# A change to a kernel

A Trainium2 kernel in raw Bass for eight cores. Each change is traced through the code before it is run; then its result is given, and at the end why.

## The inputs

The reference program's inputs, by name, type and shape, before any split over the cores:

~~~text
L0_attn_x: float32 [8, 512, 256]
L0_attn_norm_w: float32 [256]
L0_attn_norm_b: float32 [256]
L0_attn_in_w: float32 [256, 1024]
L0_attn_in_b: float32 [1024]
L0_attn_conv_w: float32 [512, 4]
L0_attn_conv_b: float32 [512]
L0_attn_bc_w: float32 [512, 32]
L0_attn_bc_b: float32 [32]
L0_attn_dtr_w: float32 [512, 16]
L0_attn_dtr_b: float32 [16]
L0_attn_dt_w: float32 [16, 512]
L0_attn_dt_b: float32 [512]
L0_attn_out_w: float32 [512, 256]
L0_attn_out_b: float32 [256]
L0_ffn_wqkv: float32 [2, 256, 1536]
L0_ffn_q_scale: float32 [2, 64]
L0_ffn_k_scale: float32 [2, 64]
L0_ffn_wo: float32 [2, 512, 256]
L0_ffn_ln_g: float32 [2, 256]
L0_ffn_ln_b: float32 [2, 256]
L0_ffn_w1: float32 [2, 256, 1364]
L0_ffn_b1: float32 [2, 1364]
L0_ffn_w2: float32 [2, 682, 256]
L0_ffn_b2: float32 [2, 256]
L1_attn_Wq: float32 [256, 1024]
L1_attn_Wk: float32 [256, 1024]
L1_attn_Wv: float32 [256, 1024]
L1_attn_Wf: float32 [256, 1024]
L1_attn_Wb: float32 [256, 16]
L1_attn_A_log: float32 [16]
L1_attn_dt_bias: float32 [1024]
L1_attn_Wg: float32 [256, 1024]
L1_attn_bg: float32 [1024]
L1_attn_Wo: float32 [1024, 256]
L1_attn_norm_w: float32 [64]
L1_ffn_W1: float32 [1024, 256]
L1_ffn_W2: float32 [256, 1024]
L1_ffn_ln_g: float32 [256]
L1_ffn_ln_b: float32 [256]
L1_ffn_router_W: float32 [128, 256]
L1_ffn_router_b: float32 [128]
L1_ffn_raw_U: float32 [128, 256]
L1_ffn_raw_V: float32 [128, 256]
L1_ffn_gamma: float32 [1, 1, 256]
~~~

## The kernel

This version passes the check below. Parts that the changes do not touch are left out, as marked.

~~~python
from contextlib import ExitStack
import numpy as np
import concourse.bass as bass
from concourse import mybir
F32 = mybir.dt.float32
BF16 = mybir.dt.bfloat16
ACT = mybir.ActivationFunctionType
ALU = mybir.AluOpType
AX = mybir.AxisListType.X
P = 128
CORES = 8
B, L, H = 1, 512, 256
NT = L // P
HC = H // P
# ... lines 15 to 17 left out
DEPTH, NH, DH, WIN = 2, 8, 64, 128
FI = NH * DH
FC = FI // P
HID = int(H * 4 * 2 / 3)
UC = -(-HID // P)
# ... lines 23 to 47 left out
    after = (i[None, :] > i[:, None]).astype(np.float32)
# ... lines 49 to 60 left out
class Banks:
# ... lines 62 to 64 left out
        for i, (key, engine) in enumerate(products):
# ... lines 66 to 72 left out
    def claim(self, pe, key):
        before = self.place[key] - len(self.banks)
        if before >= 0:
            pe.wait_ge(self.emptied_sem[self.by[before]], self.nth[before])
        return self.bank(key)
    def filled(self, eng, key):
        eng.wait_ge(self.filled_sem, self.place[key] + 1)
        return self.bank(key)
    def emptied(self, eng, key):
        i = self.place[key]
        eng.wait_ge(self.emptied_sem[self.by[i]], self.nth[i])
class Memory:
# ... lines 85 to 99 left out
    def over(self, homes, name, shape, dt=F32):
        for before, after in zip(homes, homes[1:]):
            assert self.home[before][1] == self.home[after][0], homes
# ... lines 103 to 144 left out
def block_products():
# ... lines 146 to 150 left out
    for g, (l, t) in enumerate(ATT):
# ... lines 152 to 163 left out
        out += [(("nT",) + ATT[g - 1], "act")] if g else []
        out += [(("wo", l, t), "dve")]
    out += hidden(1, 2) + [(("down", 1, 2), "dve"), (("nT", 1, 3), "act")] + hidden(1, 3) + [(("out", 1), "dve"), (("down", 1, 3), "dve")]
# ... lines 167 to 172 left out
def stage_one(nc, ctx, block, ps, mem, w, consts):
# ... lines 174 to 183 left out
    wo = [sb(f"wo{l}", [P, FC, H]) for l in range(DEPTH)]
    w1 = [sb(f"w1_{l}", [P, HC, 2 * HID]) for l in range(DEPTH)]
    w2 = [sb(f"w2_{l}", [P, UC, H]) for l in range(DEPTH)]
    out_w = sb("out_w", [P, IC, H])
# ... lines 188 to 201 left out
    zero_row = zeros[0:1, :]
    xf = sb("xf", [P, NT, H])
    xs = sb("xs", [P, NT, H])
# ... lines 205 to 216 left out
    nT = hid[:, NH * 2 * P + UC * P:].rearrange("p (c t) -> p c t", c=HC)
# ... lines 218 to 253 left out
    FB = Banks(block_products(), [ps[:, i, :] for i in range(FFN_BANKS)], sem("blk_filled"),
               {"act": sem("blk_act_emptied"), "dve": sem("blk_dve_emptied")})
# ... lines 256 to 260 left out
    shifted = [[sem(f"shifted_{l}_{t}") for t in range(NT)] for l in range(DEPTH)]
# ... lines 262 to 309 left out
    loads = {"x": [(xs[:], x_rows[0])], "ident": [(ident, const("ident"))]}
    for l in range(DEPTH):
        loads[f"qkv{l}"] = [(wqkv[l][:], wide(w["L0_ffn_wqkv"][l]))]
        loads[f"wo{l}"] = [(wo[l][:], wide(w["L0_ffn_wo"][l]))]
        loads[f"ffn{l}"] = [
            (w1[l][:], wide(w["L0_ffn_w1"][l])),
            (w2[l][:, 0:UC - 1], wide(w["L0_ffn_w2"][l, 0:(UC - 1) * P])),
            (w2[l][0:LAST, UC - 1], w["L0_ffn_w2"][l, (UC - 1) * P:HID]),
            (w2[l][LAST:LAST + 1, UC - 1], w["L0_ffn_b2"][l:l + 1]),
            (cols["ln_g"][:, l * HC:(l + 1) * HC], w["L0_ffn_ln_g"][l].rearrange("(c p) -> p c", p=P)),
            (cols["ln_b"][:, l * HC:(l + 1) * HC], w["L0_ffn_ln_b"][l].rearrange("(c p) -> p c", p=P)),
        ]
        for part in range(2):
            at, b1 = (2 * l + part) * UC, w["L0_ffn_b1"][l, part * HID:(part + 1) * HID]
            loads[f"ffn{l}"] += [
                (cols["b1"][:, at:at + UC - 1], b1[0:(UC - 1) * P].rearrange("(c p) -> p c", p=P)),
                (cols["b1"][0:LAST, at + UC - 1:at + UC], b1[(UC - 1) * P:HID].unsqueeze(1)),
            ]
    loads["window"] = [(window_table, const("window"))]
    loads["rope"] = [(rope_table, const("rope")), (scales[:, 0], w["L0_ffn_q_scale"].partition_broadcast(P)),
                     (scales[:, 1], w["L0_ffn_k_scale"].partition_broadcast(P))]
    loads["ssm_in"] = [(in_w[:], wide(w["L0_attn_in_w"])), columns("norm_w"), columns("norm_b"), columns("in_b")]
    loads["conv"] = [(conv_w[:], w["L0_attn_conv_w"].rearrange("(c p) k -> p c k", p=P)), columns("conv_b")]
    loads["ssm_rates"] = [
        (bcr_w[:, :, 0:NS], wide(w["L0_attn_bc_w"][:, 0:NS])),
        (bcr_w[:, :, 32:32 + NS], wide(w["L0_attn_bc_w"][:, NS:2 * NS])),
        (bcr_w[:, :, 64:64 + DTR], wide(w["L0_attn_dtr_w"])),
        (dt_w[:], w["L0_attn_dt_w"]), columns("dt_b"),
        (small_b[0:NS, :], w["L0_attn_bc_b"][0:NS].unsqueeze(1)),
        (small_b[32:32 + NS, :], w["L0_attn_bc_b"][NS:2 * NS].unsqueeze(1)),
        (small_b[64:64 + DTR, :], w["L0_attn_dtr_b"].unsqueeze(1)),
    ]
    loads["ssm_out"] = [(out_w[:], wide(w["L0_attn_out_w"])), (w2[1][LAST + 1:LAST + 2, UC - 1], w["L0_attn_out_b"].unsqueeze(0))]
    ORDER = ("x", "ident", "ssm_in", "conv", "qkv0", "rope", "window", "ssm_rates", "wo0", "ffn0", "qkv1", "wo1", "ffn1",
             "ssm_out")
    assert set(ORDER) == set(loads)
    loaded = {group: sem("loaded_" + group) for group in ORDER}
    def loads_done(eng, *groups):
        for group in groups:
            eng.wait_ge(loaded[group], 16 * len(loads[group]))
    def load_row(sp, n):
        if n >= 2:
            sp.wait_ge(bx_ready, 2 * (n - 1))
        sp.dma_start(brow[:, n % 2, :], rows_b[n].partition_broadcast(P)).then_inc(b_loaded[n % 2], 16)
    def rows_free(sp, point):
        j = HALF_AT.get(point)
        if j is not None and j % 2 and (j + 7) // 2 < NS:
            load_row(sp, (j + 7) // 2)
    def load_next(sp, group):
        for dst, src in later.loads[group]:
            sp.dma_start(dst, src).then_inc(later.loaded[group], 16)
    def out_bank(t):
        return (FB.bank(("out", 1)) if t // 2 else CB.bank(("out", 0)))[:, t % 2 * H:(t % 2 + 1) * H]
    @block.sync
    def _(sp):
        with nc.allow_non_contiguous_dma(reason="per-feature vectors as columns, once"):
            for group in ORDER:
                for dst, src in loads[group]:
                    sp.dma_start(dst, src).then_inc(loaded[group], 16)
            sp.wait_ge(memset_done, 1)
            for g, (l, t) in enumerate(ATT):
                if g == 0:
                    MB.emptied(sp, ("mean",))
                    sp.dma_start(rows_b, bcr[:, 0, :]).then_inc(b_stored, 16)
                    sp.wait_ge(b_stored, 16)
                    load_row(sp, 0)
                    load_row(sp, 1)
                if g == 1:
                    load_row(sp, 2)
                    load_row(sp, 3)
                if g == 3:
                    FB.filled(sp, ("v", 0, NT - 1))
                    MB.filled(sp, ("dt", IC - 1))
                    load_next(sp, "queries")
                if g == 6:
                    FB.filled(sp, ("down", 0, NT - 1))
                    load_next(sp, "setup")
                    load_next(sp, "hidden")
                if g == 7:
                    FB.filled(sp, ("v", 1, NT - 1))
# ... lines 390 to 403 stand in the diff
                sp.dma_start(xs[:, NT - 2 + i], x_rows[0][:, NT - 2 + i]).then_inc(x_again[1 + i], 16)
            FB.filled(sp, ("h", 1, NT - 1, HIDDEN_BANKS - 1))
            load_next(sp, "down")
    @block.tensor
    def _(pe):
        def mm(out, lhsT, rhs, first, last):
            return pe.matmul(out, lhsT, rhs, start=first, stop=last)
        def close(product, banks):
            product.then_inc(banks.filled_sem, 1)
        def turn(banks, key, source, n):
            bank = banks.claim(pe, key)
            for i in range(n):
                last = pe.transpose(bank[:, i * P:(i + 1) * P], source(i), ident)
            close(last, banks)
        def ssm_inputs():
            pe.wait_ge(opening["zn"], NT)
            for c in range(HC):
                turn(MB, ("zT", c), lambda t: zs[:, t, c * P:(c + 1) * P], NT)
            MB.emptied(pe, ("zT", HC - 1))
            loads_done(pe, "ssm_in")
            ssm_project("xb", 0)
        def ssm_project(name, first_chunk, chunks=range(IC)):
            for f in chunks:
                bank = MB.claim(pe, (name, f))
                at = (first_chunk + f) * P
                for c in range(HC):
                    last = mm(bank, in_w[:, c, at:at + P], zT[:, c, :], c == 0, c == HC - 1)
                close(last, MB)
        def ssm_rows():
            pe.wait_ge(xa_ready, IC)
            loads_done(pe, "ssm_rates")
            bank = FB.claim(pe, ("BCR",))
            for c in range(IC):
                last = mm(bank[0:64 + DTR, :], bcr_w[:, c, :], xa[:, c, :], c == 0, c == IC - 1)
            close(last, FB)
        def ssm_rates():
            pe.wait_ge(steps_ready, 1)
            for c in range(IC):
                bank = MB.claim(pe, ("dt", c))
                close(mm(bank, dt_w[:, c * P:(c + 1) * P], bcr[:, 2, :], True, True), MB)
        def ssm_mean():
            bank = MB.claim(pe, ("mean",))
            pe.wait_ge(dt_ready, IC)
            for c in range(IC):
                last = mm(bank[0:NS, :], mean_w[:], dt[:, c, :], c == 0, c == IC - 1)
            close(last, MB)
        def ssm_row(point):
            j = HALF_AT.get(point)
            if j is None or j % 2 == 0 and j or j == HALVES - 1:
                return
            n = (j + 1) // 2
            if n == 0:
                pe.wait_ge(c_split, 1)
            bank = CB.claim(pe, ("Crow", n))
            close(mm(bank, pick3[:, n:n + 1].to_broadcast([64 + NS, P]), bc3[:, 0, :], True, True), CB)
        def features(l, t):
            if l:
                FB.emptied(pe, ("down", l - 1, t))
            else:
                pe.wait_ge(opening["xn"], t + 1)
            rows = xf if l else xs
            turn(FB, ("hT", l, t), lambda c: rows[:, t, c * P:(c + 1) * P], HC)
        def project(l, t, names):
            FB.emptied(pe, ("hT", l, t))
            if t == 0:
                loads_done(pe, f"qkv{l}")
            for name in names:
                i = "qkv".index(name)
                bank = FB.claim(pe, (name, l, t))
                for c in range(HC):
                    last = mm(bank, hT[:, c * L + t * P:c * L + (t + 1) * P], wqkv[l][:, c, i * FI:(i + 1) * FI],
                              c == 0, c == HC - 1)
                close(last, FB)
        def turn_qk(l, t):
            g = l * NT + t
            for i, name in enumerate(("qT", "kT")):
                pe.wait_ge(qk_ready, g + 1)
                turn(FB, (name, l, t), lambda p: qk[:, i, p * P:(p + 1) * P], PAIRS)
        def scores(l, t):
            g = l * NT + t
# ... lines 484 to 530 left out
        def attend_out(l, t):
            bank = FB.claim(pe, ("wo", l, t))
            FB.emptied(pe, ("oT", l, t))
            if t == 0:
                loads_done(pe, f"wo{l}")
            for c in range(FC):
                last = mm(bank[:, 0:H], oT[:, c, :], wo[l][:, c, :], c == 0, c == FC - 1)
# ... lines 538 to 541 left out
        def ffn_in(l, t):
            pe.wait_ge(n_ready, l * NT + t + 1)
            turn(FB, ("nT", l, t), lambda c: xs[:, t, c * P:(c + 1) * P], HC)
        def ffn_hidden(l, t):
            if t == 0:
                loads_done(pe, f"ffn{l}")
            FB.emptied(pe, ("nT", l, t))
            for b in range(HIDDEN_BANKS):
                bank = FB.claim(pe, ("h", l, t, b)).rearrange("p (s i t) -> p s i t", s=2, i=2)
                for i in range(2):
                    f = 2 * b + i
                    m = P if f < UC - 1 else LAST
                    for side, at in enumerate((HID, 0)):
                        for c in range(HC):
                            last = mm(bank[0:m, side, i, :], w1[l][:, c, at + f * P:at + f * P + m], nT[:, c, :],
                                      c == 0, c == HC - 1)
                close(last, FB)
        def ffn_down(l, t):
            bank = FB.claim(pe, ("down", l, t))
            for f in range(UC):
# ... lines 562 to 564 left out
                last = mm(bank[:, 0:H], u[0:m, f, :], w2[l][0:m, f, :], f == 0, f == UC - 1)
# ... lines 566 to 627 left out
    def _(act):
# ... lines 629 to 693 left out
                i = n * IC + c
                if i == 0:
                    act.wait_ge(dt_ready, IC)
                    MB.emptied(act, ("mean",))
                if i >= 2:
                    act.wait_ge(scanned, i - 1)
                run(decay[:, i % 2, :], dt[:, c, :], ACT.Exp, scale=-(n + 1.0)).then_inc(decay_ready, 1)
        def decays(point):
            j = HALF_AT.get(point)
            if j is None:
                return
            if j == 0:
                write_decays(0)
            if j + 1 < HALVES:
                write_decays(j + 1)
        def features(l, t):
            src = FB.filled(act, ("hT", l, t))[:, 0:HC * P]
            free(run(hT_write[:, :, t * P:(t + 1) * P], split3(src, HC), ACT.Copy), FB)
        def square(l, t, i):
            g = l * NT + t
            bank = FB.filled(act, ("qk"[i], l, t))
            if g:
                act.wait_ge(rotated, g)
            run(sq[:, i, :], bank, ACT.Square).then_inc(sq_ready, 1)
        def values(l, t):
            free(run(vv[:, (l * NT + t) % 3, :], FB.filled(act, ("v", l, t)), ACT.Copy), FB)
        def turned_qk(l, t):
            for key, dst in ((("qT", l, t), qT[:]), (("kT", l, t), kT[:, (l * NT + t) % 2])):
                free(run(dst, split3(FB.filled(act, key), PAIRS), ACT.Copy), FB)
        def attention(l, t):
            g = l * NT + t
            lo = 0 if t else P
            def exps(p):
                act.wait_ge(smax_ready, g * PAIRS + p + 1)
                bank = split3(FB.filled(act, ("s", l, t, p)), 2)
                if g:
                    FB.filled(act, ("pT",) + ATT[g - 1] + (p,))
                for h in range(2):
                    last = run(sm[:, p, h, lo:2 * P], bank[:, h, lo:], ACT.Exp, bias=nmax[:, p, h:h + 1],
                               accum_out=rsum[:, p, h:h + 1])
                free(last, FB)
            def take(p):
                src = FB.filled(act, ("pT", l, t, p)).rearrange("p (h k q) -> p h k q", h=2, k=2)
                k = 0 if t else 1
                first, last = score_heads(p)
                free(run(pT[:, first:last + 1:2, k:2, :], src[:, :, k:2, :], ACT.Copy), FB)
            ahead = ATT[g + 1] if g + 1 < TILES else None
            if ahead and ahead[0]:
                features(*ahead)
            for p in range(PAIRS):
                exps(p)
            if ahead:
                square(*ahead, 0)
            take(0)
            take(1)
            if g == 0:
                rates()
            if ahead:
                values(*ahead)
            decays((l, t, "A"))
            take(2)
            if g:
                inverse_deviation(*ATT[g - 1])
            if ahead:
                square(*ahead, 1)
            take(3)
            widen_sums(g)
            decays((l, t, "B"))
            if behind(g):
                ffn_gates(*behind(g))
            tables.hold(ACT.Exp)
            if ahead:
                inverse_norms(g + 1)
            src = FB.filled(act, ("rb", l, t))
            if g:
                FB.filled(act, ("wo",) + ATT[g - 1])
            free(run(oT[:], split3(src, FC), ACT.Copy), FB)
            decays((l, t, "C"))
            if ahead:
                turned_qk(*ahead)
# ... lines 774 to 779 stand in the diff
                pairs = rsum[:, 2 * a:2 * a + 2, :].rearrange("p b i -> p i b")
                dst = rwide[:, 2 * a * P:2 * (a + 1) * P].rearrange("p (i b d) -> p i b d", i=2, b=2)
                last = run(dst, pairs.unsqueeze(3).to_broadcast([P, 2, 2, DH]), ACT.Copy)
            last.then_inc(rwide_ready, 1)
        def stage_two_norms():
            later.loads_done(act, "queries", "setup")
            run(later.squares, later.ubasis[:], ACT.Square, accum_out=later.unit[:, 0:1]).then_inc(later.prep["squares"], 1)
            act.wait_ge(later.prep["squares"], 1)
            run(later.squares, later.vbasis[:], ACT.Square, accum_out=later.unit[:, 1:2]).then_inc(later.prep["squares"], 1)
            run(later.rate[:], later.rate[:], ACT.Exp).then_inc(later.prep["rate_exp"], 1)
        def stage_two_decays(heads):
            act.wait_ge(later.prep["rates"], 1)
            for h in heads:
                last = run(later.decay_s[:, h, :], later.const("gap"), ACT.Exp, scale=later.rate[:, h:h + 1])
            last.then_inc(later.prep["decays"], 1)
        def stage_two_steps():
            rate = later.rate
            for j in range(LH // 2):
                run(later.decay_q[:, j, :], later.const("steps"), ACT.Exp, scale=rate[:, LH + j:LH + j + 1])
            run(later.decay_k[:], rate[:, 0:LH], ACT.Exp, scale=later.const("tail"))
            run(later.decay_all[:], rate[:, LH:], ACT.Exp, scale=float(P))
        def ffn_features(l, t):
            if t == 0:
                loads_done(act, f"ffn{l}")
            src = FB.filled(act, ("nT", l, t))
            for c in range(HC):
                at = l * HC + c
                last = run(nT[:, c, :], src[:, c * P:(c + 1) * P], ACT.Identity,
                           scale=cols["ln_g"][:, at:at + 1], bias=cols["ln_b"][:, at:at + 1])
            free(last, FB)
        def ffn_gates(l, t):
            g = l * NT + t
            tables.hold(ACT.Gelu)
            if g:
                FB.emptied(act, ("h",) + ATT[g - 1] + (HIDDEN_BANKS - 1,))
            for f in range(UC):
                m = P if f < UC - 1 else LAST
                at = (2 * l + 1) * UC + f
                src = FB.filled(act, ("h", l, t, f // 2)).rearrange("p (s i t) -> p s i t", s=2, i=2)
                run(gl[0:m, f, :], src[0:m, 0, f % 2, :], ACT.Gelu, bias=cols["b1"][0:m, at:at + 1]).then_inc(gelu_ready, 1)
        tables.hold(ACT.Exp)
        act.wait_ge(memset_done, 1)
        inverse_root(rstd[:], var[:], opening["var"], 1, rstd_ready)
        for t in range(NT):
            features(0, t)
        inverse_root(rstd[:], var[:], opening["var"], 2, rstd_ready)
        ssm_inputs()
        square(0, 0, 0)
        square(0, 0, 1)
        values(0, 0)
        conv_silus()
        inverse_norms(0)
        ssm_rows()
        gate_silus()
        tables.hold(ACT.Exp)
        turned_qk(0, 0)
        for l, t in ATT:
            attention(l, t)
        stage_two_norms()
        ffn_gates(1, 2)
        tables.hold(ACT.Exp)
        decays(("tail", 0))
        inverse_deviation(1, 3)
        ffn_features(1, 3)
        decays(("tail", 1))
        stage_two_decays(range(LH - UC))
        ffn_gates(1, 3)
        tables.hold(ACT.Exp)
        stage_two_steps()
        FB.emptied(act, ("h", 1, NT - 1, HIDDEN_BANKS - 1))
        stage_two_decays(range(LH - UC, LH))
    @block.vector
    def _(dve):
        chain = Chain(dve, dve_chain)
        norms = [0]
        def tt(out, a, b, op):
            return nc.vector.tensor_tensor(out, a, b, op)
        def norm_statistics(src, tiles, step, ready):
            cut = slice(tiles[0], tiles[-1] + 1)
            for t in tiles:
# ... lines 860 to 976 left out
        def attention(l, t):
# ... lines 978 to 1014 left out
            add_rows(("wo", l, t), t)
# ... lines 1016 to 1033 left out
        def add_rows(key, t):
            if key == ("wo", 0, 0):
                dve.wait_ge(xf_ready, 1)
            tt(xf[:, t, :], xf[:, t, :], FB.filled(dve, key)[:, 0:H], ALU.add)\
                .then_inc(FB.emptied_sem["dve"], 1)
        def norm_starts(l, t):
            dve.wait_ge(shifted[l][t], 16 * 3)
            norm_statistics(xs, [t], chain, var_ready)
        def norm_ends(l, t):
            dve.wait_ge(rstd_ready, 3 + l * NT + t)
            norm_rows(xs, xs, [t], n_ready)
# ... lines 1045 to 1069 left out
        opening_norm(xs, xs, opening["xn"], 1)
        loads_done(dve, "ident")
        dve.wait_ge(opening["xn"], NT)
        opening_norm(xs, zs, opening["zn"], 2)
# ... lines 1074 to 1102 left out
    def _(pool):
# ... lines 1104 to 1162 left out
        def add_x(i, tiles, key):
            pool.wait_ge(x_again[i], 16)
            FB.emptied(pool, key)
            nc.gpsimd.tensor_tensor(xf[:, tiles], xf[:, tiles], xs[:, tiles], ALU.add).then_inc(x_added, 1)
        pool.wait_ge(opening["xn"], NT)
        nc.gpsimd.tensor_copy(xf[:], xs[:]).then_inc(xf_ready, 1)
# ... lines 1169 to 1182 left out
        add_x(2, slice(3, 4), ("wo", 1, 3))
# ... lines 1184 to 1186 left out
    def add_last(dve, t):
# ... lines 1188 to 1192 left out
        added = nc.vector.tensor_tensor(xf[:, t, :], xf[:, t, :], out_bank(t), ALU.add)
# ... lines 1194 to 1201 left out
    before = Tensors()
    before.banks = [CB.bank(("Crow", NS - 1)), decay[:, 0, :], decay[:, 1, :], FB.bank(("h", 1, NT - 1, 2)),
                    FB.bank(("h", 1, NT - 1, 1)), CB.bank(("out", 0)), FB.bank(("down", 1, NT - 1)), FB.bank(("out", 1))]
    before.ident, before.xf, before.add_last, before.tables = ident, xf, add_last, tables
    before.last_down, before.biases = later_steps["down"], later_steps["biases"]
    return before, later
# ... lines 1208 to 1213 left out
def mixer_products():
# ... lines 1215 to 1221 left out
    out += [(("q", f), "act") for f in range(KC)] + [(("uT",), "act")] + [(("nT", c), "act") for c in range(HC)]
# ... lines 1223 to 1239 left out
def stage_two_state(nc, ctx, mem, w, consts):
# ... lines 1241 to 1246 left out
    s.wq, s.router, s.ubasis, s.vbasis, s.uT = over(
        ["wqkv0"], ("wq", [P, HC, KD]), ("router", [P, HC, NB]), ("ubasis", [P, H]), ("vbasis", [P, H]), ("uT", [P, HC, NB]))
# ... lines 1249 to 1257 left out
    s.gamma, s.qd = over(["bcr_w", "dt_w", "turned", "rest"], ("gamma", [P, H]), ("qd", [P, KC, P]))
# ... lines 1259 to 1263 left out
    s.wo, = over(["vv", "qT"], ("wo", [P, KC, H]))
    s.w2t, s.beta, s.top, s.mass, s.kn, s.stat, s.mv, s.var, s.rstd = over(
        ["w1_1"], ("w2t", [P, FFC, H]), ("beta", [P, NT, LH]), ("top", [P, NT, TOPK]),
        ("mass", [P, 4, NT]), ("kn", [P, NT, LH]), ("stat", [P, NT, 6]), ("mv", [P, NT, 2]), ("var", [P, NT]),
        ("rstd", [P, NT]))
    s.xn, = over(["xs"], ("xn", [P, NT, H]))
    s.zn, = over(["hT"], ("zn", [P, NT, H]))
    s.xT, = over(["brow"], ("xT", [P, HC, L]))
    s.nT, = over(["qk"], ("nT", [P, HC, L]))
# ... lines 1273 to 1291 left out
    s.loads = {
# ... lines 1293 to 1303 left out
        "values_gates": [(s.wv1[:], wide("L1_attn_Wv")[:, 1]), (s.wg[:], wide("L1_attn_Wg")),
                         (s.wo[:], wide("L1_attn_Wo"))],
# ... lines 1306 to 1313 left out
    s.prep = {step: sem("prep_" + step) for step in ("squares", "rate_exp", "rates", "unit_max", "unit_roots", "decays",
                                                     "decays_masked", "biases", "basis", "wo")}
# ... lines 1316 to 1323 left out
def stage_two(nc, ctx, block, ps, before, s, result):
    ident, xi, tables = before.ident, before.xf, before.tables
    wq, wk, wf, wg, wb, wo, w1t, w2t, router = s.wq, s.wk, s.wf, s.wg, s.wb, s.wo, s.w1t, s.w2t, s.router
# ... lines 1327 to 1329 left out
    xn, zn, xT, nT, qT, big, beta, r = s.xn, s.zn, s.xT, s.nT, s.qT, s.big, s.beta, s.r
# ... lines 1331 to 1335 left out
    hzT = nT[:, 0, :]
# ... lines 1337 to 1341 left out
    BK = Banks(mixer_products(), before.banks, sem("filled"),
# ... lines 1343 to 1379 left out
    def _(pe):
# ... lines 1381 to 1401 left out
        def routing():
            BK.emptied(pe, ("nT", HC - 1))
            bank = BK.claim(pe, ("r",))
            for t in range(NT):
                at = slice(t * P, (t + 1) * P)
                for c in range(HC):
                    last = mm(bank[:, at], nT[:, c, at], router[:, c, :], c == 0, c == HC - 1)
# ... lines 1409 to 1479 left out
        def result_hidden(t):
            at = slice(t * P, (t + 1) * P)
            bank = BK.claim(pe, ("y", t))[:, 0:H]
# ... lines 1483 to 1485 left out
        def result_mixed(t):
            bank = BK.bank(("y", t))[:, 0:H]
            for i in range(2):
                BK.emptied(pe, ("ss", t, i))
                for c in range(4 * i, 4 * i + 4):
                    last = mm(bank, oT[:, c, :], wo[:, c, :], False, c == KC - 1)
# ... lines 1492 to 1500 left out
        before.last_down()
# ... lines 1502 to 1513 left out
        for c in range(HC):
            turn(("nT", c), lambda t: zn[:, t, c * P:(c + 1) * P], NT)
# ... lines 1516 to 1540 left out
        pe.wait_ge(s.prep["wo"], 1)
# ... lines 1542 to 1554 left out
    def _(act):
# ... lines 1556 to 1600 left out
        for c in range(HC):
            take(nT[:, c, :], ("nT", c), ACT.Identity, scale=col[:, c:c + 1], bias=col[:, HC + c:HC + c + 1])
# ... lines 1603 to 1633 left out
    def _(dve):
# ... lines 1635 to 1688 left out
        def add_result(t):
            tt(xi[:, t, :], xi[:, t, :], BK.filled(dve, ("y", t))[:, 0:H], ALU.add)\
# ... lines 1691 to 1711 left out
        for t in range(NT):
            before.add_last(dve, t)
# ... lines 1714 to 1717 left out
        before.biases()
# ... lines 1719 to 1728 left out
        nc.vector.tensor_scalar(wo[:], wo[:], col[:, 2 * HC:2 * HC + 1], None, ALU.mult).then_inc(s.prep["wo"], 1)
# ... lines 1730 to 1820 left out
def kernel(**inputs):
# ... lines 1822 to 1838 left out
    result = nc.dram_tensor("result", (B, L, H), F32, kind="ExternalOutput").ap()
# ... lines 1840 to 1843 left out
~~~

## The check

Each version is built for the chip and then run in the instruction-level simulator with its race detector on. The run must end, and the outputs must be finite and agree with the reference within bounds. A version can fail by a data race, a semaphore race, a deadlock, NaN or inf, wrong values, a read of memory that it has not written, or a refusal by the build. The simulator fills memory that was never written with NaN and refuses most reads of bytes that still belong to an earlier tile. The race detector takes semaphore waits and drains, with what follows from them, as order. Queue order serves between TensorE's matmuls and transposes, except in the row-tile case below; on another engine it does not order a compute instruction's write after an earlier compute instruction's read, whatever the distance. It also counts as data races, when nothing orders them, two engines on one PSUM bank and 32-partition quadrant, reads included; two matmuls from different row tiles of one tiling mode into one bank and quadrant; and two Pool instructions in which different Q7 cores both read or both write the same 16 partitions, the cores being counted from each operand's start partition. A wait on an engine's compute instruction covers its earlier compute instructions. Most reads of SBUF or PSUM bytes last written under another tensor's name are refused, padding included.

## Change 1, to the kernel above

~~~diff
--- before.py
+++ after.py
@@ -390,14 +390,11 @@
                     load_next(sp, "keys")
                     FB.emptied(sp, ("k", 1, NT - 1))
                     load_next(sp, "decay_gates")
+                    FB.filled(sp, ("nT", 1, 1))
                     sp.dma_start(xs[:, 0:2], x_rows[0][:, 0:2]).then_inc(x_again[0], 16)
-                FB.emptied(sp, ("wo", l, t))
-                sp.dma_start(xs[:, t, 0:P], xf[:, t, 0:P]).then_inc(shifted[l][t], 16)
-                sp.dma_start(xs[1:P, t, P:H], xf[0:P - 1, t, P:H]).then_inc(shifted[l][t], 16)
-                before = xf[P - 1:P, t - 1, P:H] if t else zero_row
-                sp.dma_start(xs[0:1, t, P:H], before).then_inc(shifted[l][t], 16)
                 for part in "ABCD":
                     rows_free(sp, (l, t, part))
+            FB.emptied(sp, ("wo", 1, NT - 1))
             load_next(sp, "values_gates")
             for i in range(2):
                 FB.filled(sp, ("nT", 1, NT - 2 + i))
@@ -774,6 +771,11 @@
             if g:
                 ffn_features(*ATT[g - 1])
             decays((l, t, "D"))
+            FB.emptied(act, ("wo", l, t))
+            nc.scalar.dma_start(xs[:, t, 0:P], xf[:, t, 0:P]).then_inc(shifted[l][t], 16)
+            nc.scalar.dma_start(xs[1:P, t, P:H], xf[0:P - 1, t, P:H]).then_inc(shifted[l][t], 16)
+            before = xf[P - 1:P, t - 1, P:H] if t else zero_row
+            nc.scalar.dma_start(xs[0:1, t, P:H], before).then_inc(shifted[l][t], 16)
         def widen_sums(g):
             act.wait_ge(rinv_ready, g + 1)
             for a in range(2):
~~~

### Trace

1. Hunks in order.
 - SP, g == 7: adds `FB.filled(sp, ("nT", 1, 1))` before the reload of `xs[:, 0:2]`.
 - SP, every tile: removes the wait on `("wo", l, t)` and three shift DMAs (`xf` to `xs`, semaphore `shifted[l][t]`).
 - SP, after the loop: adds `FB.emptied(sp, ("wo", 1, NT - 1))` before `values_gates`.
 - ACT, end of `attention(l, t)`: adds the same wait and the same three DMAs through `nc.scalar`.

2. Are the moved operands legal? `nc.scalar.dma_start` is a hardware-queue DMA; the Trainium skill allows plain copies from ACT. Both sides are SBUF fp32 with contiguous last runs of 128 elements, so the `allow_non_contiguous_dma` scope left behind on SP is not needed. `before` is assigned inside `attention`, hence local. `zero_row` needs the memset: ACT runs `act.wait_ge(memset_done, 1)` ahead of all tiles, which replaces SP's wait.

3. Semaphore count: each `shifted[l][t]` still receives 3 × 16 = 48, and the vector engine waits `16 * 3`. One semaphore per tile, full total, so no partial sum can satisfy it.

4. Data for the shift, first trip (0,0): `xf[:, 0]` is written by Pool's copy, then by `add_rows`, which waits `xf_ready` and increments the `wo` emptied count. ACT waits that count. The overwritten `xs[:, 0]` was read by Pool's copy (covered by `xf_ready`), by PE's hT transpose (attention follows it) and by the opening norms, earlier on the vector engine. A middle trip, (1,1): old `xs[:, 1]` was read by PE for nT(0,1), many products before wo(1,1). It also reads `xf[127, 0]`, last written by wo(1,0), covered by the later wait. Last trip (1,3): same, with `xf[127, 2]`.

5. May a later write to `xf[127, t-1]` overtake the DMA? The order is the vector engine's `dve.wait_ge(shifted[l][t], 16 * 3)`, which does not depend on the issuing queue. The position of the down additions relative to it is left out.

6. Does ACT now wait in a ring? At the end of tile g it needs wo(g) added. By `block_products`, nT(g-1) then wo(g) close group g. nT(g-1) needs `n_ready`, hence shifted(g-1), issued by ACT at the end of g-1, and `inverse_deviation(g-1)`, which ACT runs inside g before the new wait. `ffn_features(g-1)`, the oT copy, `turned_qk(ahead)` and point D's decays also precede it. For g = 0 there is no nT. For g = 7, hidden(1,2) follows wo(1,3), so `ffn_gates(1,2)` after the wait is not needed by it. Nothing printed makes wo(g) need ACT's work of g+1; the vector lines before `add_rows` are left out.

7. SP now runs ahead; which accesses leaned on the removed waits? The `xs[:, 0:2]` reload formerly followed wo(1,2), thus nT(1,1). Now `filled(("nT", 1, 1))` covers PE's reads of tile 1 and, by PE order, tile 0; behind it stand n_ready and both completed shifts. So no overlap of writes.

8. Pool's `add_x` for tiles 0 and 1 may get `x_again[0]` earlier, possibly before shift(1,2) has read `xf[127, 1]`. Its key is left out. With the shift on ACT's queue, that order likely comes from the key. Tile 3's reload waits nT(1,3), which follows shifted(1,3).

9. `values_gates` overwrites `vv` and `qT` with `s.wo`; the added wait on wo(1,3) restores exactly the former last wait. Row loads keep `bx_ready`. Queries wait v(0,3) and dt; setup and hidden wait down(0,3); keys wait v(1,3); decay_gates wait k(1,3) emptied. Reads of layer-0 FFN weights are covered. Some homes are left out, so the lost transitive wo waits for them cannot be fully closed.

10. Could SP's new nT(1,1) wait starve the rows? nT(1,1) belongs to group 6, and SP has issued group 6's rows before g = 7. Row loads run several halves ahead, so no ring forms.

11. Weighing: no printed line gives a failure. The riskiest new access is the earlier reload of `xs[:, 0:2]`, closed by `FB.filled(sp, ("nT", 1, 1))`. The residual doubt is a race in a load whose home is unseen, then a ring through unseen vector lines. The forecast is a pass.

Verdict before the run: it passes the check (chance of passing: 75 in 100).

### Result

The version passed the check. It also gave the right result on a Trainium2 chip.

## Why change 1 passed

A near version failed with a data race:

~~~text
RaceCondition: Single-core race (core 0)
WRITE(one_xs_71) without proper synchronization with prior op READ(one_xs_71) which is PE instruction #706, but this WRITE is only synchronized with PE instructions through #691. The current op is SDMA packets on HWDGE queue of SP (qSPDynamicHW) engines 0,1,2,3,4,5,6,7,8,9,10,11,12,13,14,15 (#84 on engine 0).
Prior Instruction I-1310 :  PE Matmult wait:S[one_blk_dve_emptied]>=48 out=[dt.float32@ps_set+1024:[[4096, 128], [1, 128]]] in=[dt.float32@one_ident_50_set:[[128, 128], [1, 128]], dt.float32@one_xs_71_set+256:[[1024, 128], [1, 128]]] start_tensor_calc=True stop_tensor_calc=True is_transpose=True tile_size=(128, 128) tile_position=(0, 0) 
[cut]
~~~

From that version to this one:

~~~diff
--- before.py
+++ after.py
@@ -391,7 +391,9 @@
                     FB.emptied(sp, ("k", 1, NT - 1))
                     load_next(sp, "decay_gates")
+                    FB.filled(sp, ("nT", 1, 1))
                     sp.dma_start(xs[:, 0:2], x_rows[0][:, 0:2]).then_inc(x_again[0], 16)
                 for part in "ABCD":
                     rows_free(sp, (l, t, part))
+            FB.emptied(sp, ("wo", 1, NT - 1))
             load_next(sp, "values_gates")
             for i in range(2):
~~~

The riskiest place is the reload of `xs[:, 0:2]` at g == 7. In the old kernel SP had already waited for `FB.emptied(sp, ("wo", l, t))` at (1,2); by `block_products`, PE fills nT(1,1) before that product. The change moves this wait to ACT, so SP could reach the reload early. `FB.filled(sp, ("nT", 1, 1))` supplies the lost order: its increment is on the last transpose of that product, and a wait on an engine's compute instruction covers its earlier compute instructions.

The near version lacks that line. The message shows SP's write to xs racing PE #706, a transpose reading xs at element 256 in rows of 1024, which is tile 1, c = 0. It is likely nT(1,1)'s first transpose. SP was ordered with PE only through #691; the waits left before the reload, the last of them `FB.emptied(sp, ("k", 1, NT - 1))`, evidently do not reach it. The rule, from the check: a DMA write needs a semaphore path after another engine's read of the same bytes.

The other line, `FB.emptied(sp, ("wo", 1, NT - 1))`, restores the loop's former last wait before `values_gates`, which rewrites `vv` and `qT`. The message does not test it; removing it alone is not run.

ACT's new wait forms no ring: `inverse_deviation` and `ffn_features` for the previous tile come before it. The chip result was also right.

The trace in hindsight. The forecast was right. Step 7 decided it: "`filled(("nT", 1, 1))` covers PE's reads of tile 1 and, by PE order, tile 0". The near run's message supports this reason, since without the line the reload raced a read of tile 1. Step 9 rightly treated the added `wo` wait as the replacement for the loop's last one, though no message tests it.



Steps 5, 6, 8 and 9 rested partly on left-out lines: vector code before `add_rows`, the key of `add_x` for tiles 0 and 1, and the homes of several loads. The pass settles those doubts for the checked program: no race and no ring was found. It does not show which unseen line closes each.

To carry over. When DMAs and the wait before them move to another queue, list every later DMA on the old queue that relied on that wait, and check that each still has a semaphore path from the last read of the bytes it overwrites.
